# A change to a kernel

A Trainium2 kernel in raw Bass. Each change is traced through the code before it is run; then its result is given, and at the end why.

## The inputs

From the reference program:

~~~python
kernel_name = 'mk_adaln_ffn_d1_seqx_r8_3cc887'
~~~

The reference program's inputs, by name, type and shape:

~~~text
x: float32 [4, 256, 128]
cond_64: float32 [4, 64]
mask_BxS_bf1: bool [4, 256]
L0_cond_g_norm: float32 [128]
L0_cond_Wq: float32 [128, 1024]
L0_cond_Wkv: float32 [128, 128]
L0_cond_q_scale: float32 [64]
L0_cond_k_scale: float32 [64]
L0_cond_null_attn_bias: float32 [16]
L0_cond_w0: float32 [1, 128]
L0_cond_b0: float32 [128]
L0_cond_g0: float32 [128]
L0_cond_w1: float32 [128, 128]
L0_cond_b1: float32 [128]
L0_cond_g1: float32 [128]
L0_cond_w2: float32 [128, 16]
L0_cond_b2: float32 [16]
L0_cond_Wout: float32 [1024, 128]
L0_cond_g_out: float32 [128]
L0_ffn_n1_w: float32 [128]
L0_ffn_n2_w: float32 [128]
L0_ffn_wq: float32 [128, 128]
L0_ffn_wk: float32 [128, 128]
L0_ffn_wv: float32 [128, 128]
L0_ffn_wo: float32 [128, 128]
L0_ffn_qn_w: float32 [8]
L0_ffn_kn_w: float32 [8]
L0_ffn_gate_w: float32 [4, 128]
L0_ffn_e0_up: float32 [256, 128]
L0_ffn_e0_down: float32 [128, 256]
L0_ffn_e1_w1: float32 [256, 128]
L0_ffn_e1_w2: float32 [256, 128]
L0_ffn_e1_down: float32 [128, 256]
L0_ffn_e2_l1: float32 [256, 128]
L0_ffn_e2_l2: float32 [256, 256]
L0_ffn_e2_l3: float32 [256, 256]
L0_ffn_e2_l4: float32 [128, 256]
L0_ffn_e3_down: float32 [128, 128]
L0_ffn_e3_up: float32 [256, 128]
L0_ffn_e3_out: float32 [128, 256]
~~~

## The kernel

This version passes the check below. Parts that the changes do not touch are left out, as marked.

~~~python
from contextlib import ExitStack
import concourse.bass as bass
from concourse import mybir
F32 = mybir.dt.float32
BF16 = mybir.dt.bfloat16
U8 = mybir.dt.uint8
ALU = mybir.AluOpType
ACT = mybir.ActivationFunctionType
AX = mybir.AxisListType
P = 128
B, S, D = 4, 256, 128
T = S // P
H, DH = 16, 64
M = H // 2
HD = D // H
HID = 256
E = 4
SLOT = (0, 1, 0, 0, 1, 0)
PART_STEPS = 8
GATE_STEPS = 21
PROJECTED_AT = (0, 0, 3072, 1024)
OFF = 32
DN = D - OFF
KEYS = S + 1
GT = 3 * P
TW = GT + S
XS = 3 * P
EPS = 1.1920929e-07
FAR = 1e30
ROOM = 60.0
C_GN, C_N1, C_N2, C_QS, C_KS, C_NULL = range(6)
C_ALL = C_NULL + 1
R_GO, R_W0, R_B0, R_G0, R_B1, R_G1 = (D * i for i in range(6))
R_QS, R_KS = (6 * D + DH * i for i in range(2))
R_QN, R_KN = 6 * D + 2 * DH, 6 * D + 2 * DH + HD
R_ALL = R_KN + HD
A_KV, A_W1, A_W2 = 0, P, 2 * P
A_Q = A_W2 + H
A_O = A_Q + H * DH
A_ALL = A_O + M * D
W_QKV = 0
W_O = W_QKV + 3 * D
W_G = W_O + DN
# ... lines 44 to 51 left out
W_DN = W_U3 + HID
W_ALL = W_DN + E * 2 * DN
def adaln_ffn(nc, x_d, cols_d, rows_d, small_d, mask_d, wa_d, wb_d, out_d):
    with ExitStack() as ctx:
        def sb(name, shape, dt=F32):
            return ctx.enter_context(nc.sbuf_tensor(name, shape, dt))
        def ps(name, shape):
            return ctx.enter_context(nc.psum_tensor(name, shape, F32))
        def sem(name):
            return ctx.enter_context(nc.semaphore(name))
        table_d = nc.dram_tensor("bias_table", (H, TW), F32, kind="Internal").ap()
        zinv_d = nc.dram_tensor("softmax_inverse_sums", (B, P, S), F32, kind="Internal").ap()
# ... lines 64 to 69 left out
        wa = sb("wa", [P, A_ALL])
        wb = sb("wb", [P, W_ALL])
        ident = sb("ident", [P, P])
        sum_rows = sb("sum_rows", [P, 4, 32])
# ... lines 74 to 166 left out
        xfT = keys_space[:, 0:B * S].rearrange("p (b i) -> p b i", b=B)
        h0 = o_raw[:, 0:2, :]
        h1 = o_raw[:, 2:4, :]
        h2a = o_raw[:, 4:6, :]
        h2b = o_raw[:, 6:8, :]
        h2c = on[:, 0:2, :]
        h3a = on[:, 2, :]
        h3b = on[:, 3:5, :]
        th1 = on[:, 5:7, :]
        si1 = spread[:, 0:2, :]
        banks = ps("banks", [P, 4096])
        sc = banks[:, 0:2048]
        oa = banks[:, 2048:3072]
        tm = banks[:, 3072:4096]
        turned_bf = banks[:].bitcast(BF16)[:, 2048:4096]
        zb = tm[:, 0:512]
        mb = tm[:, 512:1024]
        hb2 = mb[:, 0:S]
        yo2 = zb[:, S:S + T * DN]
        names = """ld_x ld_cols ld_rows ld_small ld_mask ld_wa ld_wb
            consts zeroed cleared sums_cleared mask_ready shifts pos_ready
# ... lines 188 to 191 left out
            qk_chunk qk_x exp_done px_exp px_ready mult_done pv_done z_done o_evac
            zmax_done zinv_ready zinv_stored zinv_spread on_ready y_done y_parts y_stat y_var y_rstd y_norm x2_done
            r_stat r_var r_rstd h2_ready h2_turned hT2_ready qkv_done raw_ready sq2_ready s64_ready l64_ready r64_ready qkn_ready
            v2_done sq_x_ready p3_dve
            v2f_ready part_done parts_ready parts_turned operands2_ready qk2_chunk exp2_done pv2_done o2_evac o2_turned ao_ready ao_turned
            aoT_ready wo_done x3_done p4_dve
            f_stat f_var f_rstd f_ready f_turned xfT_ready gate_done lg_ready gate_w xs_ready gates
            gate_exp res_part u_done u_act silu_a h1_ready down_done stored""".split()
        s = {n: sem(n) for n in names}
        block = ctx.enter_context(nc.Block())
        def spread_from(dram, b, g, e):
            src = dram[b]
            return bass.AP(tensor=src.tensor, offset=src.offset + (2 * g + e) * S, ap=[[0, DH], [32 * S, 4], [1, S]])
        def tiles(a, b):
            return a[:, bass.ds(T * b, T)]
        def quarter(a, h):
            return a[:, 4 * h:4 * (h + 1)]
        def home(a, i):
            return a[:, T * (i % 2):T * (i % 2 + 1)]
        def slot(t):
            return banks[:, 1024 * (t % 3):1024 * (t % 3 + 1)]
        def halves(a, n):
            return a.rearrange("p (a c) -> p a c", a=n)
        @block.sync
        def _(sp):
            sp.dma_start(x[:], x_d.rearrange("(n p) d -> p n d", p=P)).then_inc(s["ld_x"], 16)
            sp.dma_start(rows[:], bass.AP(tensor=rows_d.tensor, offset=0, ap=[[0, P], [1, R_ALL]])).then_inc(s["ld_rows"], 16)
            sp.dma_start(cols[:], cols_d).then_inc(s["ld_cols"], 16)
            sp.dma_start(small[:], small_d).then_inc(s["ld_small"], 16)
            sp.dma_start(wa[:], wa_d).then_inc(s["ld_wa"], 16)
            sp.dma_start(mask_u8[:], mask_d).then_inc(s["ld_mask"], 16)
            sp.dma_start(wb[:], wb_d).then_inc(s["ld_wb"], 16)
            sp.wait_ge(s["table_ready"], 1)
            sp.dma_start(table_d, table[:]).then_inc(s["table_stored"], 16)
            sp.wait_ge(s["table_stored"], 16)
            for g in range(2):
                for e in range(2):
                    src = bass.AP(tensor=table_d.tensor, offset=(8 * g + e) * TW + 1, ap=[[1, P], [2 * TW, 4], [1, S]])
                    sp.dma_start(eb0[:, e, 4 * g:4 * g + 4], src).then_inc(s[f"windows_loaded_{g}"], 16)
            for e in range(2):
                for k in range(2):
                    src = bass.AP(tensor=table_d.tensor, offset=e * TW + P - 1, ap=[[2 * TW, 1], [2 * TW, M], [1, 1]])
                    sp.dma_start(ebx[k:k + 1, e, :, k:k + 1], src, allow_slow_non_contiguous=True).then_inc(s["bias_loaded"], 16)
# ... lines 235 to 248 left out
            with sp.Fori(0, B) as b:
                sp.wait_ge(s["res_part"], T * E * (b + 1))
                sp.dma_start(out_d.rearrange("(b n p) d -> p b n d", p=P, n=T)[:, b], tiles(x, b)).then_inc(s["stored"], 16)
            sp.wait_ge(s["stored"], 16 * B)
# ... lines 253 to 255 left out
            def step(ins):
                n[0] += 1
                ins.then_inc(s["zeroed"], 1)
                pool.wait_ge(s["zeroed"], n[0])
# ... lines 260 to 275 left out
            def rstd(var, eps, ve_, out, ready, done, count, base):
                pool.wait_ge(ready, base + 1)
                pool.tensor_tensor(ve_, var, eps[:, 0:var.shape[1]], ALU.add).then_inc(count, 1)
                pool.wait_ge(count, base + 1)
                pool.tensor_tensor(out, ve_, minus_half[:, 0:var.shape[1]], ALU.pow).then_inc(done, 1)
            def inverse_roots(ss, out, ready, i, done):
                pool.wait_ge(s[ready], i + 1)
                pool.tensor_tensor(out, ss, minus_half[:, 0:ss.shape[1]], ALU.pow).then_inc(s[done], 1)
            def query_roots(t):
                inverse_roots(qss[:, t], qin[:, t], "qss_ready", t, "qinv_ready")
            def later_windows(g):
                pool.wait_ge(s[f"windows_loaded_{g}"], 32)
                pool.tensor_copy(eb1[:, :, 4 * g:4 * g + 4], eb0[:, :, 4 * g:4 * g + 4, 0:P]).then_inc(s["windows_copied"], 1)
# ... lines 289 to 303 left out
            def last_normalised():
                b = B - 1
                pool.wait_ge(s["zinv_spread"], 64 * B)
                pool.wait_ge(s["o_evac"], 2 * B)
                pool.tensor_tensor(ob[b % 2][:], ob[b % 2][:], spread[:], ALU.mult).then_inc(s["on_ready"], 1)
            def rstd_of_y(b):
                rstd(mv[:, :, 1], ln_eps, ve[:], rs[:], s["y_stat"], s["y_rstd"], s["y_var"], b)
# ... lines 311 to 314 left out
            def group_rstd(i):
                rstd(sum_sq[:, 0:T], rms_eps, ve_rms[:, 0:T], rs_rms[:, 0:T], s["r_stat"], s["r_rstd"], s["r_var"], i)
            def values2_in_place(b):
                pool.wait_ge(s["v2_done"], b + 1)
                if b:
                    pool.wait_ge(s["pv2_done"], 2 * b)
                pool.tensor_copy(v2f[:, :, :, 0:HD], v2[:, b]).then_inc(s["v2f_ready"], 1)
# ... lines 322 to 339 left out
        def _(act):
            nc_ = nc.scalar
            def bias_tanh(layer):
                act.wait_ge(s["bias_tanh_in"], layer + 1)
                nc_.activation(ht, hb, ACT.Tanh, scale=0.5).then_inc(s["bias_tanh"], 1)
            def bias_table():
                act.wait_ge(s["bias_top"], 1)
                nc_.activation(table[:, P - 1:P - 1 + S], mb[0:H, S:2 * S], ACT.Exp, bias=top[:, 3:4])
                nc_.activation(null_row, zeros[0:H, :], ACT.Exp, bias=top[:, 0:1]).then_inc(s["table_ready"], 1)
            def keys_values_raw(b):
                act.wait_ge(s["kv_proj"], b + 1)
                nc_.copy(kvs[:, b, 0:P - 1], zb[:, 0:P - 1])
                nc_.copy(kvs[:, b, P:KEYS], zb[:, P:KEYS]).then_inc(s["kv_raw"], 1)
            def keys_values_tokens(b):
                act.wait_ge(s["kv_turned"], b + 1)
                nc_.copy(kvt[:, b].rearrange("p t c -> p (t c)"), zb[:, 0:XS]).then_inc(s["kvt_ready"], 1)
            def key_norms():
                act.wait_ge(s["kvt_ready"], B)
                nc_.activation(ksq, kvt[:].rearrange("p b t c -> p (b t) c")[:, :, 0:DH], ACT.Square).then_inc(s["ksq_ready"], 1)
            def key_roots():
                nc_.preload_act_table(ACT.Sqrt)
                act.wait_ge(s["kss_ready"], 1)
                nc_.activation(ksr[:], kss[:], ACT.Sqrt).then_inc(s["ksr_ready"], 1)
            def keys_out(b):
                act.wait_ge(s["k_turned"], b + 1)
                at = 512 * (b % 2)
                nc_.activation(kT[:, b], oa[:, at:at + 2 * P], ACT.Copy, scale=qk_scale[:, 0:1])
                for e in range(2):
                    r = slice(DH * e, DH * (e + 1))
                    last = nc_.activation(kx[r, b, e], oa[r, at + 2 * P:at + 2 * P + 2], ACT.Copy, scale=qk_scale[r, 0:1])
                last.then_inc(s["kt_ready"], 1)
            def query_squares(t):
                act.wait_ge(s["q_proj"], t + 1)
                if t > 1:
                    act.wait_ge(s["qss_raw"], t - 1)
                nc_.activation(qsq[t % 2], slot(t).rearrange("p (h d) -> p h d", h=H), ACT.Square).then_inc(s["qsq_ready"], 1)
            def queries_out(t):
                act.wait_ge(s["q_turned"], t + 1)
                b, i = divmod(t, T)
                nc_.copy(qt[:, b, :, P * i:P * (i + 1)], halves(tm, M)).then_inc(s["qt_ready"], 1)
            act.wait_ge(s["cleared"], 1)
# ... lines 381 to 416 left out
            def group_read(i):
                at = PROJECTED_AT[i]
                act.wait_ge(s["qkv_done"], i + 1)
                group = halves(banks[:, at:at + 512 * T], T)
                if i > 1:
                    act.wait_ge(s["qkn_ready"], i - 1)
                nc_.copy(home(qk_raw, i), group[:, :, 0:2 * D]).then_inc(s["raw_ready"], 1)
            def group_values(i):
                at = PROJECTED_AT[i]
                act.wait_ge(s["qkv_done"], i + 1)
                group = halves(banks[:, at:at + 512 * T], T)
                nc_.copy(v2[:, i].rearrange("p t h d -> p t (h d)"), group[:, :, 2 * D:3 * D]).then_inc(s["v2_done"], 1)
            def group_squares(i):
                act.wait_ge(s["raw_ready"], i + 1)
                if i:
                    act.wait_ge(s["s64_ready"], i)
                nc_.activation(sq2, home(qk_raw, i), ACT.Square).then_inc(s["sq2_ready"], 1)
            def group_roots(i):
                act.wait_ge(s["s64_ready"], i + 1)
                nc_.activation(home(l64, i), home(v64, i), ACT.Ln).then_inc(s["l64_ready"], 1)
                act.wait_ge(s["l64_ready"], i + 1)
                nc_.activation(home(r64, i), home(l64, i), ACT.Exp, scale=-0.5).then_inc(s["r64_ready"], 1)
            def weights(b, c):
                act.wait_ge(s["qk_chunk"], 6 * b + c + 1)
                if b:
                    act.wait_ge(s["z_done"], 2 * b - 1 + c // 3)
                k = c % 3 // 2
                nc_.activation(pb[c], sc[:, 1024 * (c % 2):1024 * (c % 2 + 1)], ACT.Exp,
                               bias=key_shift[:, b, k:k + 1]).then_inc(s["exp_done"], 1)
            def extra_weights(b):
                act.wait_ge(s["qk_x"], b + 1)
                if b:
                    act.wait_ge(s["z_done"], 2 * b)
                nc_.activation(px[0:2], mb[0:2, 0:32].rearrange("p (e m q) -> p e m q", e=2, m=M), ACT.Exp,
                               bias=key_shift[0:2, b, 2:3]).then_inc(s["px_exp"], 1)
            def evacuate(b, g):
                act.wait_ge(s["pv_done"], 2 * b + g + 1)
                if b > 1:
                    act.wait_ge(s["y_done"], b - 1)
                nc_.copy(ob[b % 2][:, 4 * g:4 * g + 4], halves(oa, 4)).then_inc(s["o_evac"], 1)
            weights(0, 0)
            weights(0, 1)
# ... lines 459 to 475 left out
            def chunk2(b, c):
                nc_.activation(pb[c], sc[:, 1024 * SLOT[c]:1024 * (SLOT[c] + 1)], ACT.Exp, bias=shift2[:, 3:4]).then_inc(s["exp2_done"], 1)
            def evacuate2(b, g):
                nc_.copy(o2s[:, g], oa[:, 512 * g:512 * (g + 1)]).then_inc(s["o2_evac"], 1)
            def turned(b):
                act.wait_ge(s["ao_turned"], b + 1)
                nc_.copy(aoT[:], tm[:, 0:S]).then_inc(s["aoT_ready"], 1)
# ... lines 483 to 550 left out
            act.wait_ge(s["qk2_chunk"], 23)
            chunk2(3, 4)
            act.wait_ge(s["qk2_chunk"], 24)
            chunk2(3, 5)
            def gate_exponential(h):
                act.wait_ge(s["gates"], GATE_STEPS * h + 7)
                nc_.activation(quarter(ga[2], h), quarter(lg, h), ACT.Exp).then_inc(s["gate_exp"], 1)
            act.wait_ge(s["pv2_done"], 7)
            act.wait_ge(s["o2_turned"], 3)
            evacuate2(3, 1)
            turned(2)
            act.wait_ge(s["pv2_done"], 8)
            evacuate2(3, 0)
            gate_exponential(0)
            def unit(b, n, out, func=ACT.Gelu, scale=1.0, width=512):
                act.wait_ge(s["u_done"], 8 * b + n + 1)
                src = sc[:, 512 * (n % 4):512 * (n % 4) + width]
                nc_.activation(out, src if width < 512 else halves(src, 2), func, scale=scale).then_inc(s["u_act"], 1)
            def first_units(b):
                unit(b, 0, h2a)
                unit(b, 1, h3a, width=S)
                act.wait_ge(s["down_done"], 2 * b)
                unit(b, 2, h0)
                unit(b, 3, h2b)
            def tanh_unit(b):
                unit(b, 4, th1, ACT.Tanh, 0.5)
            def last_units(b):
                unit(b, 6, h3b)
                unit(b, 7, h2c)
            nc_.preload_act_table(ACT.Gelu)
            first_units(0)
            tanh_unit(0)
            turned(B - 1)
            last_units(0)
            first_units(1)
            tanh_unit(1)
            last_units(1)
            nc_.preload_act_table(ACT.Exp)
            gate_exponential(1)
            nc_.preload_act_table(ACT.Gelu)
            with act.Fori(2, B) as b:
                first_units(b)
                tanh_unit(b)
                last_units(b)
        @block.vector
        def _(dve):
            v = nc.vector
            n = [0]
            def step(ins):
                n[0] += 1
                ins.then_inc(s["bias_dve"], 1)
                dve.wait_ge(s["bias_dve"], n[0])
            def row(r, width=D):
                return rows[:, r:r + width]
            def bias_stats():
                for t in range(T):
                    last = v.bn_stats(bst[:, t], hb[:, t])
                step(last)
                for t in range(T):
                    last = v.bn_aggr(bmv[:, t], bst[:, t])
                last.then_inc(s["bias_var"], 1)
            def bias_norm(layer, gain):
                dve.wait_ge(s["bias_rstd"], layer + 1)
                for t in range(T):
                    last = v.tensor_scalar(hb[:, t], hb[:, t], bmv[:, t, 0:1], brs[:, t:t + 1], ALU.subtract, ALU.mult)
                step(last)
                v.tensor_tensor(hb, hb, row(gain)[:, None, :].to_broadcast([P, T, D]), ALU.mult).then_inc(s["bias_tanh_in"], 1)
            def bias_silu(layer):
                dve.wait_ge(s["bias_tanh"], layer + 1)
                v.scalar_tensor_tensor(hb, ht, 1.0, hb, ALU.add, ALU.mult).then_inc(s["bias_turn_in"], 1)
            def bias_transposed(layer):
                dve.wait_ge(s["bias_turned"], layer + 1)
                v.tensor_scalar(hT[:], mb[:, 0:S], 0.5, None, ALU.mult).then_inc(s["bias_hT"], 1)
            def transposed(h):
                dve.wait_ge(s["xt_done"], h + 1)
                gain = cols[:, C_GN:C_GN + 1]
                src = halves(sc[:, 512 * h:512 * (h + 1)], T)
                dst = xk[:, T * h:T * (h + 1)]
                v.tensor_scalar(dst[:, :, 0:P - 1], src[:, :, P - 2::-1], gain, None, ALU.mult)
                v.tensor_scalar(dst[:, :, P:S], src[:, :, S - 2:P - 2:-1], gain, None, ALU.mult)
                v.tensor_scalar(dst[:, :, S:KEYS], src[:, :, S - 1:S], gain, None, ALU.mult)
                v.tensor_scalar(xb[:, T * h:T * (h + 1)], src, gain, None, ALU.mult).then_inc(s["xb_ready"], 1)
            def key_sums():
                dve.wait_ge(s["ksq_ready"], 1)
                part = kss[:].rearrange("p b t -> p (b t)")
                v.tensor_reduce(part[:, :, None], ksq, AX.X, ALU.add).then_inc(s["kss_raw"], 1)
                dve.wait_ge(s["kss_raw"], 1)
                v.tensor_scalar(part, part, 1e-24, None, ALU.max).then_inc(s["kss_ready"], 1)
            def keys_scaled():
                dve.wait_ge(s["ksr_ready"], 1)
                v.reciprocal(kin[:], ksr[:]).then_inc(s["kinv_ready"], 1)
                dve.wait_ge(s["kinv_ready"], 1)
                n = 3 * B
                v.tensor_tensor(kn, kvt[:].rearrange("p b t c -> p (b t) c")[:, :, None, 0:DH].to_broadcast([P, n, 2, DH]),
                                kin[:].rearrange("p b t -> p (b t)")[:, :, None, None].to_broadcast([P, n, 2, DH]), ALU.mult).then_inc(s["kn_ready"], 1)
            def query_sums(t):
                dve.wait_ge(s["qsq_ready"], t + 1)
                v.tensor_reduce(qss[:, t, :, None], qsq[t % 2], AX.X, ALU.add).then_inc(s["qss_raw"], 1)
                dve.wait_ge(s["qss_raw"], t + 1)
                v.tensor_scalar(qss[:, t], qss[:, t], 1e-24, None, ALU.max).then_inc(s["qss_ready"], 1)
            def queries_scaled(t):
                dve.wait_ge(s["qinv_ready"], t + 1)
                if t > 1:
                    dve.wait_ge(s["q_turned"], t - 1)
                v.tensor_tensor(qn[t % 2].rearrange("p (h d) -> p h d", h=H), slot(t).rearrange("p (h d) -> p h d", h=H),
                                qin[:, t, :, None].to_broadcast([P, H, DH]), ALU.mult).then_inc(s["qn_ready"], 1)
            def x_stats(h):
                for t in range(4 * h, 4 * (h + 1)):
                    last = v.bn_stats(st_x[:, t], x[:, t])
                last.then_inc(s["x_parts"], 1)
                dve.wait_ge(s["x_parts"], h + 1)
                for t in range(4 * h, 4 * (h + 1)):
                    last = v.bn_aggr(mv_x[:, t], st_x[:, t])
                last.then_inc(s["x_stat"], 1)
            def x_centred(h):
                dve.wait_ge(s["x_rstd"], h + 1)
                for t in range(4 * h, 4 * (h + 1)):
                    v.tensor_scalar(xc[:, t], x[:, t], mv_x[:, t, 0:1], rs_x[:, t:t + 1], ALU.subtract, ALU.mult).then_inc(s["xc_ready"], 1)
            def bias_first():
                dve.wait_ge(s["ld_rows"], 16)
                dve.wait_ge(s["pos_ready"], 1)
                for t in range(T):
                    last = v.scalar_tensor_tensor(hb[:, t], row(R_W0), pos[:, t:t + 1], row(R_B0), ALU.mult, ALU.add)
                step(last)
                bias_stats()
            def bias_second():
                dve.wait_ge(s["bias_mm1"], 1)
                step(v.tensor_tensor(hb, halves(mb[:, S:2 * S], T), row(R_B1)[:, None, :].to_broadcast([P, T, D]), ALU.add))
                bias_stats()
            def bias_maximum():
                dve.wait_ge(s["ld_small"], 16)
                dve.wait_ge(s["bias_mm2"], 1)
                v.tensor_reduce(top[:, 0:1], mb[0:H, S:2 * S], AX.X, ALU.max)
                step(v.tensor_tensor(top[:, 1:2], small[:, 1:2], small[:, 0:1], ALU.subtract))
                step(v.tensor_tensor(top[:, 2:3], top[:, 0:1], top[:, 1:2], ALU.max))
                v.tensor_scalar(top[:, 3:4], top[:, 2:3], -1.0, None, ALU.mult)
                v.tensor_tensor(top[:, 0:1], top[:, 1:2], top[:, 2:3], ALU.subtract).then_inc(s["bias_top"], 1)
            def shifts():
                dve.wait_ge(s["ld_mask"], 16)
                v.tensor_copy(mask[:], mask_u8[:]).then_inc(s["mask_ready"], 1)
                for sh, (rq, rk, width), bound in ((shift1, (R_QS, R_KS, DH), 8.0), (shift2, (R_QN, R_KN, HD), HD ** 0.5)):
                    for i, r in enumerate((rq, rk)):
                        last = v.tensor_reduce(sh[:, i:i + 1], row(r, width), AX.X, ALU.max, apply_absolute_value=True)
                    step(last)
# ... lines 695 to 742 left out
            def square_sums(first, n, stat):
                part = x2[:, first:first + n]
                v.tensor_tensor(sq_x[:, 0:n], part, part, ALU.mult).then_inc(s["sq_x_ready"], 1)
                n_sq[0] += 1
                dve.wait_ge(s["sq_x_ready"], n_sq[0])
                v.tensor_reduce(sum_sq[:, 0:n, None], sq_x[:, 0:n], AX.X, ALU.add).then_inc(stat, 1)
            def over_rms(first, n, ready):
                v.tensor_tensor(xc[:, first:first + n], x2[:, first:first + n], rs_rms[:, 0:n, None].to_broadcast([P, n, D]),
                                ALU.mult).then_inc(ready, 1)
            def group_sums(i):
                dve.wait_ge(s["x2_done"], i + 1)
                square_sums(T * i, T, s["r_stat"])
            def group_scaled(i):
                dve.wait_ge(s["r_rstd"], i + 1)
                over_rms(T * i, T, s["h2_ready"])
            def group_gain(i):
                dve.wait_ge(s["h2_turned"], i + 1)
                v.tensor_scalar(hT2[:, S * (i % 2):S * (i % 2 + 1)], hb2, cols[:, C_N1:C_N1 + 1], D ** 0.5, ALU.mult, ALU.mult).then_inc(s["hT2_ready"], 1)
            def group_head_sums(i):
                dve.wait_ge(s["sq2_ready"], i + 1)
                v.tensor_reduce(home(s64, i), sq2.rearrange("p t (h d) -> p t h d", d=HD), AX.X, ALU.add).then_inc(s["p3_dve"], 1)
                dve.wait_ge(s["p3_dve"], 4 * i + 1)
                v.tensor_scalar(home(v64, i), home(s64, i), 1.0 / HD, EPS, ALU.mult, ALU.add).then_inc(s["s64_ready"], 1)
# ... lines 766 to 780 left out
            def weigh(b, c):
                g, k = divmod(c, 3)
                dve.wait_ge(s["exp_done"], 6 * b + c + 1)
                if k < 2:
                    p, w = pb[c].rearrange("p (e m i) -> p e m i", e=2, m=2), eb0[:, :, 4 * g + 2 * k:4 * g + 2 * k + 2]
                else:
                    p, w = pb[c].rearrange("p (e m i) -> p e m i", e=2, m=4), eb1[:, :, 4 * g:4 * g + 4]
                v.tensor_tensor(p, p, w, ALU.mult).then_inc(s["mult_done"], 1)
            def weigh_extra(b):
                dve.wait_ge(s["px_exp"], b + 1)
                v.tensor_tensor(px[0:2], px[0:2], ebx[:], ALU.mult).then_inc(s["px_ready"], 1)
            def normalised(b):
                dve.wait_ge(s["zinv_spread"], 64 * (b + 1))
                dve.wait_ge(s["o_evac"], 2 * (b + 1))
                v.tensor_tensor(ob[b % 2][:], ob[b % 2][:], spread[:], ALU.mult).then_inc(s["on_ready"], 1)
            def inverse_sums(b):
                dve.wait_ge(s["z_done"], 2 * b + 2)
                v.tensor_scalar(zmx[:], zb[:, 0:S], 1e-37, None, ALU.max).then_inc(s["zmax_done"], 1)
                dve.wait_ge(s["zmax_done"], b + 1)
                if b:
                    dve.wait_ge(s["zinv_stored"], 16 * b)
                v.reciprocal(zin[:], zmx[:]).then_inc(s["zinv_ready"], 1)
            def stats_y(b):
                dve.wait_ge(s["y_done"], b + 1)
                for t in range(T):
                    last = v.bn_stats(st[:, t], mb[:, S + D * t:S + D * (t + 1)])
                last.then_inc(s["y_parts"], 1)
                dve.wait_ge(s["consts"], 1)
                dve.wait_ge(s["y_parts"], b + 1)
                for t in range(T):
                    last = v.bn_aggr(mv[:, t], st[:, t])
                last.then_inc(s["y_stat"], 1)
            def scaled_y(b):
                dve.wait_ge(s["y_rstd"], b + 1)
                for t in range(T):
                    last = v.tensor_scalar(yn[:, t], mb[:, S + D * t:S + D * (t + 1)], mv[:, t, 0:1], rs[:, t:t + 1], ALU.subtract, ALU.mult)
                last.then_inc(s["y_norm"], 1)
                dve.wait_ge(s["y_norm"], b + 1)
                v.tensor_tensor(tiles(x2, b), yn[:], row(R_GO)[:, None, :].to_broadcast([P, T, D]), ALU.mult).then_inc(s["x2_done"], 1)
            def norm_y(b):
                stats_y(b)
                scaled_y(b)
            def split(b):
# ... lines 824 to 826 left out
                def part(ins):
                    ins.then_inc(s["part_done"], 1)
                    n[0] += 1
                    return n[0]
                def after(i):
                    dve.wait_ge(s["part_done"], PART_STEPS * b + i)
                def times(a, n):
                    return a[:, :, None, :].to_broadcast([P, T * H, n, HD])
                dve.wait_ge(s["parts_turned"], 2 * b)
                k_scaled = part(v.tensor_tensor(kg, k, gain2[:, None, :].to_broadcast([P, T * H, HD]), ALU.mult))
# ... lines 837 to 852 left out
            def operands_out(b, g):
                dve.wait_ge(s["parts_turned"], 2 * b + g + 1)
                v.tensor_copy(qkT2[:, :, 4 * g:4 * g + 4], turned_bf.rearrange("p (w m i) -> p w m i", w=2, m=4)).then_inc(s["operands2_ready"], 1)
            def weighted_outputs(b):
                dve.wait_ge(s["o2_turned"], b + 1)
                view = tm.rearrange("p (n r k) -> p n r k", n=2 * 4, r=4)
                v.reciprocal(rz2[:], view[:, :, :, HD:HD + 1]).then_inc(s["p4_dve"], 1)
                dve.wait_ge(s["p4_dve"], b + 2)
                v.tensor_tensor(ao[:].rearrange("p t (g r d) -> p (t g) r d", g=4, r=4), view[:, :, :, 0:HD],
                                rz2[:].to_broadcast([P, 2 * 4, 4, HD]), ALU.mult).then_inc(s["ao_ready"], 1)
            def add_attention(b):
                dve.wait_ge(s["wo_done"], b + 1)
                v.tensor_tensor(tiles(x2, b)[:, :, OFF:D], tiles(x2, b)[:, :, OFF:D],
                                halves(yo2, T), ALU.add).then_inc(s["x3_done"], 1)
            weigh(0, 0)
            weigh(0, 1)
# ... lines 869 to 880 left out
            def weigh_with_group(b, i):
                stats_y(i)
                weigh(b, 2)
                scaled_y(i)
                group_sums(i)
                weigh(b, 3)
                group_scaled(i)
                weigh(b, 4)
                group_gain(i)
                weigh(b, 5)
# ... lines 891 to 928 left out
            split(3)
            weighted_outputs(1)
            operands_out(3, 0)
            operands_out(3, 1)
            add_attention(1)
            def gate_norm(h):
                dve.wait_ge(s["x3_done"], 2 * h + 2)
                square_sums(4 * h, 4, s["f_stat"])
                dve.wait_ge(s["f_rstd"], h + 1)
                over_rms(4 * h, 4, s["f_ready"])
            def gate_gain(h, turned):
                dve.wait_ge(s["f_turned"], h + 1)
                v.tensor_scalar(xfT[:, 2 * h:2 * h + 2], halves(turned, 2), cols[:, C_N2:C_N2 + 1], D ** 0.5, ALU.mult, ALU.mult).then_inc(s["xfT_ready"], 1)
            def gate_logits(h, logits):
                dve.wait_ge(s["gate_done"], h + 1)
                v.tensor_copy(quarter(lg, h), halves(logits, 4)).then_inc(s["lg_ready"], 1)
            def silu_expert(b):
                dve.wait_ge(s["u_act"], 7 * b + 5)
                v.scalar_tensor_tensor(si1, th1, 1.0, halves(sc[:, 0:512], 2), ALU.add, ALU.mult).then_inc(s["silu_a"], 1)
                dve.wait_ge(s["silu_a"], b + 1)
                dve.wait_ge(s["u_done"], 8 * b + 6)
                dve.wait_ge(s["down_done"], 2 * b)
                v.tensor_tensor(h1, si1, halves(sc[:, 512:1024], 2), ALU.mult).then_inc(s["h1_ready"], 1)
            m = [0]
            def gate(ins):
                m[0] += 1
                ins.then_inc(s["gates"], 1)
                dve.wait_ge(s["gates"], m[0])
            NT = 4
            def gate_inputs(h):
                dve.wait_ge(s["lg_ready"], h + 1)
                clean, num, _, _, _, isn = (quarter(t, h) for t in ga)
                logits, top1 = quarter(lg, h), quarter(g1[0], h)
                gate(v.tensor_scalar(num, logits, 3.4028235e38, -3.4028235e38, ALU.min, ALU.max))
                gate(v.tensor_tensor(isn.bitcast(mybir.dt.int32), logits, logits, ALU.is_equal))
                gate(v.memset(clean, 0.0))
                gate(v.copy_predicated(clean, isn.bitcast(mybir.dt.int32), num))
                gate(v.tensor_reduce(top1, clean, AX.X, ALU.max))
                gate(v.tensor_tensor(num, clean, top1[:, :, None].to_broadcast([P, NT, E]), ALU.subtract))
                gate(v.tensor_copy(logits, num))
            def gate_weights(h):
                dve.wait_ge(s["gate_exp"], h + 1)
                clean, num, prob, sel, share, _ = (quarter(t, h) for t in ga)
                total, whole, inverse = (quarter(g1[i], h) for i in range(3))
                above, equal, first = (quarter(t, h) for t in gc)
                gate(v.tensor_reduce(whole, prob, AX.X, ALU.add))
                gate(v.reciprocal(inverse, whole))
                gate(v.tensor_tensor(sel, prob, inverse[:, :, None].to_broadcast([P, NT, E]), ALU.mult))
                mine = sel[:, :, :, None].to_broadcast([P, NT, E, E])
                other = sel[:, :, None, :].to_broadcast([P, NT, E, E])
                before = tri[:, None, :, :].to_broadcast([P, NT, E, E])
                gate(v.tensor_tensor(above, other, mine, ALU.is_gt))
                gate(v.tensor_tensor(equal, other, mine, ALU.is_equal))
                gate(v.tensor_tensor(first, equal, before, ALU.mult))
                gate(v.tensor_tensor(equal, above, first, ALU.add))
                gate(v.tensor_reduce(num, equal, AX.X, ALU.add))
                gate(v.scalar_tensor_tensor(clean, num, 2.0, sel, ALU.is_lt, ALU.mult))
                gate(v.tensor_reduce(total, clean, AX.X, ALU.add))
                gate(v.tensor_scalar(whole, total, 1e-8, None, ALU.add))
                gate(v.reciprocal(inverse, whole))
                gate(v.tensor_tensor(share, clean, inverse[:, :, None].to_broadcast([P, NT, E]), ALU.mult))
                gate(v.tensor_scalar(share[:, :, 1:2], share[:, :, 1:2], 0.5, None, ALU.mult))
                assert m[0] == GATE_STEPS * (h + 1)
            wts = ga[4]
            def add_experts(b):
                for t in range(T):
                    dve.wait_ge(s["down_done"], 2 * b + t + 1)
                    for i in range(E):
                        dst = x[:, T * b + t, OFF:D]
                        last = v.scalar_tensor_tensor(dst, oa[:, 512 * t + DN * i:512 * t + DN * (i + 1)],
                                                      wts[:, T * b + t, i:i + 1], dst, ALU.mult, ALU.add)
                        last.then_inc(s["res_part"], 1)
                        dve.wait_ge(s["res_part"], T * E * b + E * t + i + 1)
            gate_norm(0)
            weighted_outputs(2)
            gate_gain(0, sc[:, 1024:1536])
            gate_logits(0, sc[:, 1536:1536 + 4 * E])
            gate_inputs(0)
            add_attention(2)
            gate_weights(0)
            weighted_outputs(3)
            silu_expert(0)
            add_attention(3)
            gate_norm(1)
            dve.wait_ge(s["xs_ready"], 1)
            add_experts(0)
            gate_gain(1, zb)
            silu_expert(1)
            gate_logits(1, mb[:, 0:4 * E])
            gate_inputs(1)
            add_experts(1)
            gate_weights(1)
            dve.wait_ge(s["xs_ready"], 2)
            with dve.Fori(2, B) as b:
# ... lines 1023 to 1025 left out
        def _(pe):
            mm, turn = nc.tensor.matmul, nc.tensor.transpose
            def bias_turn(layer):
                pe.wait_ge(s["bias_turn_in"], layer + 1)
                for t in range(T):
                    last = turn(mb[:, D * t:D * (t + 1)], hb[:, t], ident[:])
                last.then_inc(s["bias_turned"], 1)
            def keys_values(b):
                pe.wait_ge(s["xb_ready"], b // 2 + 1)
                if b:
                    pe.wait_ge(s["kvt_ready"], b)
                mm(zb[:, 0:KEYS], wa[:, A_KV:A_KV + 2 * DH], xk[:, b], start=True, stop=True).then_inc(s["kv_proj"], 1)
            def turn_keys_values(b):
                pe.wait_ge(s["kv_raw"], b + 1)
                for t, first in enumerate((0, P, S - 1)):
                    last = turn(zb[:, P * t:P * (t + 1)], kvs[:, b, first:first + P], ident[:])
                last.then_inc(s["kv_turned"], 1)
            def turn_keys(b):
                if b < 2:
                    pe.wait_ge(s["kn_ready"], 1)
                    pe.wait_ge(s["qn_ready"], 6)
                else:
                    pe.wait_ge(s["kt_ready"], b - 1)
                for t in range(3):
                    last = turn(oa[:, 512 * (b % 2) + P * t:512 * (b % 2) + P * (t + 1)], kn[:, 3 * b + t].rearrange("p e d -> p (e d)"), ident[:])
                last.then_inc(s["k_turned"], 1)
            def queries(t):
                b, i = divmod(t, T)
                if t > 2:
                    pe.wait_ge(s["qn_ready"], t - 2)
                for k in range(2):
                    last = mm(slot(t)[:, 512 * k:512 * (k + 1)], xb[:, b, P * i:P * (i + 1)], wa[:, A_Q + 512 * k:A_Q + 512 * (k + 1)], start=True, stop=True)
                last.then_inc(s["q_proj"], 1)
            def turn_queries(t):
                pe.wait_ge(s["qn_ready"], t + 1)
                if t:
                    pe.wait_ge(s["qt_ready"], t)
                else:
                    pe.wait_ge(s["table_ready"], 1)
                for m in range(M):
                    last = turn(tm[:, P * m:P * (m + 1)], qn[t % 2][:, P * m:P * (m + 1)], ident[:])
                last.then_inc(s["q_turned"], 1)
# ... lines 1068 to 1078 left out
            for t in range(T):
                last = mm(mb[:, S + D * t:S + D * (t + 1)], hT[:, P * t:P * (t + 1)], wa[:, A_W1:A_W1 + D], start=True, stop=True)
            last.then_inc(s["bias_mm1"], 1)
            pe.wait_ge(s["xb_ready"], 2)
# ... lines 1083 to 1092 left out
            pe.wait_ge(s["bias_hT"], 2)
            mm(mb[0:H, S:2 * S], wa[:, A_W2:A_W2 + H], hT[:], start=True, stop=True).then_inc(s["bias_mm2"], 1)
            turn_keys_values(3)
            queries(3)
# ... lines 1097 to 1109 left out
            def scores(b, c):
                g, k = divmod(c, 3)
                if 6 * b + c < 2:
                    pe.wait_ge(s["qn_ready"], 2 * B - 1 + c)
                else:
                    pe.wait_ge(s["exp_done"], 6 * b + c - 1)
                for e in range(2):
# ... lines 1117 to 1122 left out
                    out = sc[:, 1024 * (c % 2) + 512 * e:1024 * (c % 2) + 512 * (e + 1)]
                    last = mm(out.rearrange("p (m i) -> p m i", m=rhs.shape[1]), lhs, rhs, start=True, stop=True)
                last.then_inc(s["qk_chunk"], 1)
            def extra_scores(b):
                if b > 2:
                    pe.wait_ge(s["y_norm"], b - 2)
                elif b == 0:
                    pe.wait_ge(s["qt_ready"], 2 * B)
                for e in range(2):
                    last = mm(mb[0:2, 16 * e:16 * (e + 1)].rearrange("p (m q) -> p m q", q=2), kx[:, b, e],
                              qt[:, b, :, P - 1:S:P], start=True, stop=True)
                last.then_inc(s["qk_x"], 1)
            def values(b, g):
# ... lines 1136 to 1142 left out
                for k in range(2):
                    for part in range(3):
                        for e in range(2):
                            out = oa[DH * e:DH * (e + 1), 512 * k:512 * (k + 1)]
                            by_pair = out.rearrange("p (m i) -> p m i", m=2)
                            if part == 0:
# ... lines 1149 to 1151 left out
                            else:
                                out, rhs = by_pair[:, :, P - 1:S:P], px[:, e, 4 * g + 2 * k:4 * g + 2 * k + 2]
                            last = mm(out, vn[:, b, part], rhs, start=(part == 0), stop=(part == 2))
                last.then_inc(s["pv_done"], 1)
            def sums(b, g):
                if g == 0 and b:
                    pe.wait_ge(s["zmax_done"], b)
                elif g == 0:
                    pe.wait_ge(s["qt_ready"], 2 * B)
                late = pb[3 * g + 2].rearrange("p (e m i) -> p e m i", e=2, m=4)
                for e in range(2):
                    for part in range(3):
                        for r in range(4):
# ... lines 1165 to 1169 left out
                            else:
                                out, rhs = out[:, P - 1:S:P], px[:, e, 4 * g + r]
                            last = mm(out, sum_rows[:, 2 * g + e], rhs, start=(g == 0 and e == 0 and part == 0),
                                      stop=(g == 1 and e == 1 and part == 2), skip_group_check=True)
                last.then_inc(s["z_done"], 1)
            def out_product(b):
                pe.wait_ge(s["on_ready"], b + 1)
                for t in range(T):
                    for m in range(M):
                        last = mm(mb[:, S + D * t:S + D * (t + 1)], ob[b % 2][:, m, P * t:P * (t + 1)],
                                  wa[:, A_O + D * m:A_O + D * (m + 1)], start=(m == 0), stop=(m == M - 1))
                last.then_inc(s["y_done"], 1)
            def turn2(i):
                pe.wait_ge(s["h2_ready"], i + 1)
                for t in range(T):
                    last = turn(hb2[:, D * t:D * (t + 1)], xc[:, T * i + t], ident[:])
                last.then_inc(s["h2_turned"], 1)
            def project2(i):
                at = PROJECTED_AT[i]
                pe.wait_ge(s["hT2_ready"], i + 1)
                for t in range(T):
                    last = mm(banks[:, at + 512 * t:at + 512 * t + 3 * D], hT2[:, S * (i % 2) + P * t:S * (i % 2) + P * (t + 1)],
                              wb[:, W_QKV:W_QKV + 3 * D], start=True, stop=True)
                last.then_inc(s["qkv_done"], 1)
            pe.wait_ge(s["qt_ready"], T)
# ... lines 1195 to 1199 left out
            def turn_parts(b, g):
                pe.wait_ge(s["parts_ready"], b + 1)
                for w in range(2):
                    by_token = parts[:, w].rearrange("p (t h) s d -> p t (h s d)", t=T)
                    for m in range(4):
                        for t in range(T):
                            at = 1024 * w + S * m + P * t
                            last = turn(turned_bf[:, at:at + P], by_token[:, t, P * (4 * g + m):P * (4 * g + m + 1)], ident_bf[:])
                last.then_inc(s["parts_turned"], 1)
# ... lines 1209 to 1245 left out
            def turn_outputs(b):
                pe.wait_ge(s["o2_evac"], 2 * (b + 1))
                if b:
                    pe.wait_ge(s["x3_done"], b)
                for t in range(T):
                    for k in range(4):
                        last = turn(tm[:, 512 * t + P * k:512 * t + P * (k + 1)], o2s[:, k // 2, S * (k % 2) + P * t:S * (k % 2) + P * (t + 1)], ident[:])
                last.then_inc(s["o2_turned"], 1)
            def turn_back(b):
                pe.wait_ge(s["ao_ready"], b + 1)
                for t in range(T):
                    last = turn(tm[:, P * t:P * (t + 1)], ao[:, t], ident[:])
                last.then_inc(s["ao_turned"], 1)
            def out_product2(b):
                pe.wait_ge(s["aoT_ready"], b + 1)
                for t in range(T):
                    last = mm(yo2[:, DN * t:DN * (t + 1)], aoT[:, P * t:P * (t + 1)], wb[:, W_O:W_O + DN], start=True, stop=True)
                last.then_inc(s["wo_done"], 1)
            def attend_with_group(b, i):
                scores(b, 2)
                scores(b, 3)
                scores(b, 4)
                values(b, 0)
                scores(b, 5)
                turn2(i)
                sums(b, 0)
                pe.wait_ge(s["ld_wb"], 16)
                pe.wait_ge(s["exp_done"], 6 * b + 5)
                project2(i)
# ... lines 1275 to 1397 left out
            def gate_turns(h, turned):
                pe.wait_ge(s["f_ready"], h + 1)
                for t in range(4):
                    last = turn(turned[:, D * t:D * (t + 1)], xc[:, 4 * h + t], ident[:])
                last.then_inc(s["f_turned"], 1)
            def gate_logits(h, logits):
                pe.wait_ge(s["xfT_ready"], h + 1)
                for t in range(4):
                    last = mm(logits[:, E * t:E * (t + 1)], xfT[:, 2 * h + t // 2, P * (t % 2):P * (t % 2 + 1)], wb[:, W_G:W_G + E],
                              start=True, stop=True)
                last.then_inc(s["gate_done"], 1)
# ... lines 1409 to 1417 left out
            def layer(n, w, src, outs=2):
                chunks = len(src)
                for o in range(outs):
                    for i, part in enumerate(src):
                        last = mm(sc[:, 512 * (n % 4) + S * o:512 * (n % 4) + S * (o + 1)],
                                  wb[:, w + HID * i + P * o:w + HID * i + P * (o + 1)], part, start=(i == 0), stop=(i == chunks - 1))
                last.then_inc(s["u_done"], 1)
            def layer_0(b):
                pe.wait_ge(s["silu_a"], b)
                layer(0, W_L1, [xfT[:, b]])
            def layer_1(b):
                pe.wait_ge(s["h1_ready"], b)
                layer(1, W_D3, [xfT[:, b]], 1)
            def layer_2(b):
                pe.wait_ge(s["u_act"], 7 * b)
                layer(2, W_E0, [xfT[:, b]])
            def layer_3(b):
                pe.wait_ge(s["u_act"], 7 * b + 1)
                layer(3, W_L2, [h2a[:, 0], h2a[:, 1]])
            def layer_4(b):
                layer(4, W_E11, [xfT[:, b]])
            def layer_5(b):
                pe.wait_ge(s["u_act"], 7 * b + 2)
                layer(5, W_E12, [xfT[:, b]])
            def layer_6(b):
                pe.wait_ge(s["u_act"], 7 * b + 3)
                layer(6, W_U3, [h3a])
            def layer_7(b):
                pe.wait_ge(s["u_act"], 7 * b + 4)
                layer(7, W_L3, [h2b[:, 0], h2b[:, 1]])
            def first_layers(b):
                layer_0(b)
                layer_1(b)
                layer_2(b)
                layer_3(b)
            def last_layers(b):
                layer_4(b)
                layer_5(b)
                layer_6(b)
                layer_7(b)
            def down(b):
                pe.wait_ge(s["h1_ready"], b + 1)
                pe.wait_ge(s["u_act"], 7 * b + 6)
                pe.wait_ge(s["res_part"], T * E * b)
                for t in range(T):
                    for i, h in ((0, h0), (1, h1), (3, h3b), (2, h2c)):
                        if t == 0 and i == 2:
                            pe.wait_ge(s["u_act"], 7 * b + 7)
                        for k in range(2):
                            w = W_DN + (2 * i + k) * DN
                            last = mm(oa[:, 512 * t + DN * i:512 * t + DN * (i + 1)], h[:, k, P * t:P * (t + 1)], wb[:, w:w + DN],
                                      start=(k == 0), stop=(k == 1))
                    last.then_inc(s["down_done"], 1)
            layer_0(0)
            layer_1(0)
            turn_outputs(3)
            layer_2(0)
            pe.wait_ge(s["lg_ready"], 1)
            layer_3(0)
            layer_4(0)
            turn_back(3)
            layer_5(0)
            layer_6(0)
            out_product2(3)
            layer_7(0)
            down(0)
            first_layers(1)
            gate_turns(1, zb)
            last_layers(1)
            gate_logits(1, mb[:, 0:4 * E])
            down(1)
            with pe.Fori(2, B) as b:
                first_layers(b)
                last_layers(b)
                down(b)
def kernel(**a):
    import numpy as np
    from concourse import bacc
    from concourse.bass_utils import run_bass_kernel_spmd
    a = {k: np.asarray(v) for k, v in a.items()}
    c = {k[len("L0_cond_"):]: v for k, v in a.items() if k.startswith("L0_cond_")}
    f = {k[len("L0_ffn_"):]: v for k, v in a.items() if k.startswith("L0_ffn_")}
    cond = a["cond_64"]
    def chunks(w):
        return np.concatenate([w[i:i + P] for i in range(0, w.shape[0], P)], axis=1)
    cols = np.stack([c["g_norm"], f["n1_w"], f["n2_w"], np.tile(c["q_scale"], 2), np.tile(c["k_scale"], 2),
                     np.concatenate([cond[0], cond[1]])], axis=1)
    rows = np.concatenate([c["g_out"], c["w0"][0], c["b0"], c["g0"], c["b1"], c["g1"], c["q_scale"], c["k_scale"],
                           f["qn_w"], f["kn_w"]])[None]
    wa = np.concatenate([c["Wkv"], c["w1"], c["w2"], c["Wq"], chunks(c["Wout"])], axis=1)
    downs = [chunks(f[n][OFF:].T) for n in ("e0_down", "e1_down", "e2_l4", "e3_out")]
    wb = np.concatenate([f["wq"].T, f["wk"].T, f["wv"].T, f["wo"][OFF:].T, f["gate_w"].T, f["e0_up"].T, f["e1_w1"].T,
                         f["e1_w2"].T, f["e2_l1"].T, chunks(f["e2_l2"].T), chunks(f["e2_l3"].T), f["e3_down"].T,
                         f["e3_up"].T] + downs, axis=1)
    assert wa.shape[1] == A_ALL and wb.shape[1] == W_ALL and rows.shape[1] == R_ALL
    told = a["mask_BxS_bf1"]
    mask = np.zeros((P, B, 3), told.dtype)
# ... lines 1515 to 1518 left out
    arrays = {"x": a["x"].reshape(B * S, D), "cols": cols, "rows": rows, "small": np.stack([c["b2"], c["null_attn_bias"]], axis=1),
              "mask": mask, "wa": wa, "wb": wb}
    arrays = {f"in_{k}": np.ascontiguousarray(v) for k, v in arrays.items()}
    nc = bacc.Bacc("TRN2", target_bir_lowering=False, num_devices=1)
    ins = [nc.dram_tensor(k, v.shape, mybir.dt.from_np(v.dtype), kind="ExternalInput").ap() for k, v in arrays.items()]
    out = nc.dram_tensor("out", (B * S, D), F32, kind="ExternalOutput").ap()
    adaln_ffn(nc, *ins, out)
    r = run_bass_kernel_spmd(nc, [arrays], core_ids=[0])
    return r.results[0]["out"].reshape(B, S, D)
~~~

## The check

Each version is built for the chip and then run in the instruction-level simulator with its race detector on. The run must end, and the outputs must be finite and agree with the reference within bounds. A version can fail by a data race, a semaphore race, a deadlock, NaN or inf, wrong values, a read of memory that it has not written, or a refusal by the build. The simulator fills memory that was never written with NaN and refuses most reads of bytes that still belong to an earlier tile.

## Change 1, to the kernel above

~~~diff
--- before.py
+++ after.py
@@ -210,6 +210,8 @@
             return a[:, T * (i % 2):T * (i % 2 + 1)]
         def slot(t):
             return banks[:, 1024 * (t % 3):1024 * (t % 3 + 1)]
+        def expert_sums(t, n):
+            return banks[:, 2048 + 1024 * t + 512 * n:2048 + 1024 * t + 512 * (n + 1)]
         def halves(a, n):
             return a.rearrange("p (a c) -> p a c", a=n)
         @block.sync
@@ -569,7 +571,7 @@
             def first_units(b):
                 unit(b, 0, h2a)
                 unit(b, 1, h3a, width=S)
-                act.wait_ge(s["down_done"], 2 * b)
+                act.wait_ge(s["down_done"], 2 * T * b)
                 unit(b, 2, h0)
                 unit(b, 3, h2b)
             def tanh_unit(b):
@@ -947,7 +949,7 @@
                 v.scalar_tensor_tensor(si1, th1, 1.0, halves(sc[:, 0:512], 2), ALU.add, ALU.mult).then_inc(s["silu_a"], 1)
                 dve.wait_ge(s["silu_a"], b + 1)
                 dve.wait_ge(s["u_done"], 8 * b + 6)
-                dve.wait_ge(s["down_done"], 2 * b)
+                dve.wait_ge(s["down_done"], 2 * T * b)
                 v.tensor_tensor(h1, si1, halves(sc[:, 512:1024], 2), ALU.mult).then_inc(s["h1_ready"], 1)
             m = [0]
             def gate(ins):
@@ -992,13 +994,15 @@
             wts = ga[4]
             def add_experts(b):
                 for t in range(T):
-                    dve.wait_ge(s["down_done"], 2 * b + t + 1)
-                    for i in range(E):
+                    for k, i in enumerate((0, 1, 3, 2)):
+                        n, j = divmod(k, 2)
+                        if j == 0:
+                            dve.wait_ge(s["down_done"], 2 * T * b + 2 * t + n + 1)
                         dst = x[:, T * b + t, OFF:D]
-                        last = v.scalar_tensor_tensor(dst, oa[:, 512 * t + DN * i:512 * t + DN * (i + 1)],
+                        last = v.scalar_tensor_tensor(dst, expert_sums(t, n)[:, DN * j:DN * (j + 1)],
                                                       wts[:, T * b + t, i:i + 1], dst, ALU.mult, ALU.add)
                         last.then_inc(s["res_part"], 1)
-                        dve.wait_ge(s["res_part"], T * E * b + E * t + i + 1)
+                        dve.wait_ge(s["res_part"], T * E * b + E * t + k + 1)
             gate_norm(0)
             weighted_outputs(2)
             gate_gain(0, sc[:, 1024:1536])
@@ -1460,14 +1464,15 @@
                 pe.wait_ge(s["u_act"], 7 * b + 6)
                 pe.wait_ge(s["res_part"], T * E * b)
                 for t in range(T):
-                    for i, h in ((0, h0), (1, h1), (3, h3b), (2, h2c)):
-                        if t == 0 and i == 2:
-                            pe.wait_ge(s["u_act"], 7 * b + 7)
-                        for k in range(2):
-                            w = W_DN + (2 * i + k) * DN
-                            last = mm(oa[:, 512 * t + DN * i:512 * t + DN * (i + 1)], h[:, k, P * t:P * (t + 1)], wb[:, w:w + DN],
-                                      start=(k == 0), stop=(k == 1))
-                    last.then_inc(s["down_done"], 1)
+                    for n, pair in enumerate((((0, h0), (1, h1)), ((3, h3b), (2, h2c)))):
+                        for j, (i, h) in enumerate(pair):
+                            if t == 0 and i == 2:
+                                pe.wait_ge(s["u_act"], 7 * b + 7)
+                            for k in range(2):
+                                w = W_DN + (2 * i + k) * DN
+                                last = mm(expert_sums(t, n)[:, DN * j:DN * (j + 1)], h[:, k, P * t:P * (t + 1)], wb[:, w:w + DN],
+                                          start=(k == 0), stop=(k == 1))
+                        last.then_inc(s["down_done"], 1)
             layer_0(0)
             layer_1(0)
             turn_outputs(3)
@@ -1482,9 +1487,11 @@
             layer_7(0)
             down(0)
             first_layers(1)
+            pe.wait_ge(s["res_part"], T * E)
             gate_turns(1, zb)
             last_layers(1)
             gate_logits(1, mb[:, 0:4 * E])
+            pe.wait_ge(s["lg_ready"], 2)
             down(1)
             with pe.Fori(2, B) as b:
                 first_layers(b)
~~~

### Trace

1. The diff, hunk by hunk.
- New helper `expert_sums(t, n)`: columns 2048 + 1024t + 512n of `banks`, 512 wide. (0,0) is bank 4, (0,1) bank 5, (1,0) bank 6, (1,1) bank 7.
- ACT `first_units`: the `down_done` threshold goes from 2b to 2·T·b.
- DVE `silu_expert`: the same threshold change.
- DVE `add_experts`: experts are taken in order 0, 1, 3, 2, sources are in `expert_sums`, there is one `down_done` wait per pair, and `res_part` counts by k.
- PE `down`: one pair per bank, one `down_done` increment per pair.
- PE main line: new waits `res_part >= T * E` before `gate_turns(1, zb)` and `lg_ready >= 2` before `down(1)`.

2. Indices and shapes. With t=1, n=1 the last column is 2048+1024+512+512 = 4096, the end of `banks`. A pair fills DN·2 = 96·2 = 192 columns, 96 for each j. Every matmul output stays in one bank and runs over 128 partitions. DVE has one PSUM tensor input, `expert_sums(...)`; `dst` is SBUF and the scalar is `wts`. These are legal.

3. Does each DVE read find the expert it names? PE pair 0 is (0,h0),(1,h1); pair 1 is (3,h3b),(2,h2c). DVE k=0..3 gives i=0,1,3,2 with (n,j)=(0,0),(0,1),(1,0),(1,1). Expert 3 is at j=0 of n=1 in both, expert 2 at j=1. `W_DN + (2 * i + k) * DN` still goes by i. The mapping holds, and only the fp32 addition order changes.

4. Accumulation bits. In one bank, j=0 runs `start=True` then `stop=True`, and only then does j=1 start. By the Trainium skill's PSUM page a `first_mm` matmul clears bits over the whole bank, not data. The j=0 sum is already complete, so nothing is lost.

5. Count of `down_done`. Each `down` now increments T·2 = 4 times. After `down(0)`: 4, after `down(1)`: 8, at the end 16. DVE for b=0 waits for 1, 2, 3, 4; for b=1 for 5, 6, 7, 8; for b=3, t=1, n=1 for 12+2+1+1 = 16. `first_units(1)` and `silu_expert(1)` wait for 4, meaning all of `down(0)` has finished reading h0 and h1. The thresholds 0, 4, 8, 12 fit.

6. Count of `res_part`. Eight per b. Waits are 8b+4t+k+1: b=0, t=1, k=3 gives 8; b=3 gives 32. Sync waits T·E·(b+1), which is 8, 16, 24, 32. `down(b)` waits 8b, so banks 4 to 7 have been read before block b overwrites them. This covers b=1, 2, 3; at b=0 the wait is for zero and orders nothing.

7. Do the new PE waits close a cycle? After `first_layers(1)` PE waits for `res_part` 8. DVE reaches `add_experts(0)` through `add_attention(3)`, `gate_norm(1)` and `xs_ready`; it needs `down_done` 1 to 4, already issued by `down(0)`, and does not need `f_turned` 2. `gate_norm(1)` needs Pool's `f_rstd` and PE's earlier `wo_done`. `first_layers(1)` itself needs `silu_a` 1, `h1_ready` 1, `u_act` 7 and 8; `unit(1,0)` needs only `u_done` 9 from `layer_0(1)`. No cycle is visible.

8. The wait for `lg_ready` 2 before `down(1)`. DVE does `gate_gain(1)`, `silu_expert(1)`, `gate_logits(1)`. These need `f_turned` 2, `u_act` 7+5 = 12, `u_done` 14, `down_done` 4 and `gate_done` 2; `u_act` 12 comes from ACT's `tanh_unit(1)`, which waits for PE's `layer_4(1)`, and the others come from PE work before the wait or from `down(0)`. It is met. It also closes the write of bank 7 by `down(1)` against the copy of `mb[:, 0:16]`.

9. Bank 6 around `gate_turns(1, zb)`. `down(0)` leaves expert sums in `zb[:, 0:192]`. The turns overwrite them, but only after `res_part` 8, when all of `add_experts(0)` has completed. Then `gate_gain(1, zb)` reads bank 6 and increments `xfT_ready`, which PE's `gate_logits(1)` awaits before `down(1)`. Closed.

10. First trip of `down`, t=1, which now enters banks 6 and 7. Who used them last? `turn_outputs(3)` writes all of `tm`; `weighted_outputs(3)` reads it on DVE and increments `ao_ready` to 4, awaited by `turn_back(3)`. That closes bank 7. In bank 6, `turn_back(3)` writes `tm[:, 0:256]`; ACT's `turned(3)` reads it, and `out_product2(3)` waits `aoT_ready` 4. Closed as well.

11. The last reader of bank 6 remains. `out_product2(3)` writes `yo2`, which is `zb[:, 256:448]`, and increments `wo_done` to 4. DVE's `add_attention(3)` waits `wo_done` 4, reads `halves(yo2, T)` and increments `x3_done` to 4. Is that read ordered before `down(0)` writes `expert_sums(1, 0)`, which is `zb[:, 0:192]`?

12. PE order after `out_product2(3)` is `layer_7(0)`, `down(0)`. Waits: `u_act` 4, `h1_ready` 1, `u_act` 6, `res_part` 0, `u_act` 7. `h1_ready` 1 comes from `silu_expert(0)`, which stands before `add_attention(3)` on DVE, so it says nothing of the later read. For `u_act` 7, ACT runs `first_units(0)`, `tanh_unit(0)`, `turned(3)`, `last_units(0)`, waiting on `u_done`, `ao_turned` and `down_done` 0, with no `x3_done`. The first PE wait that depends on a later DVE step is `res_part` 8, after `down(0)`. So nothing orders the read against the write.

13. The columns are disjoint: 256 to 447 read, 0 to 191 written. The Trainium skill's PSUM page says a TensorE write and a VectorE read of one bank and quadrant collide even at disjoint columns, so the guard must be by bank. Both accesses span 128 partitions. The old `down(0)` wrote only `oa`, banks 4 and 5, so the missing `x3_done` wait did not matter.

14. Does the time between them help? All t=0 matmuls and the Gelu of unit 7 lie before the t=1 write, so the read will usually be over. That is a likely timing, not an order; a slower DVE meets the collision. The kernel elsewhere guards disjoint columns of a bank: `extra_scores` writes `mb[0:2, 0:32]` and waits `y_norm`, which tracks reads of `mb[:, S:2S]`.

15. Banks 4 and 5 in `down(0)`. `evacuate2(3, 0)` on ACT reads `oa` before unit 0, and `evacuate2(3, 1)` is earlier still; `turn_outputs(3)` waits `o2_evac` 8. Closed.

16. Weighing. Mapping, counts, bits and the two added waits hold, and no deadlock shows. The one fault is in the first trip: PE's write of bank 6 in `down(0)`, t=1, n=0, against DVE's `add_attention(3)` read of the same bank, with no semaphore path between them. The bytes do not overlap, so values would remain right in the likely timing. The forecast is a reported PSUM bank race, with doubt only over whether the detector judges by bank and ordering or by overlap in bytes or time.

Verdict before the run: it fails with a data race (chance of passing: 24 in 100).

### Result

The version failed with a data race.

~~~text
PsumBankConflict: PSUM bank conflict (core 0): PE WRITE(banks) and the earlier DVE READ(banks) both use PSUM bank 6, partitions 0-31, and nothing orders them: the earlier instruction is DVE instruction #296 and engine PE is only synchronized with DVE instructions through #295.
Prior Instruction I-1213 : DVE TensorTensor wait:S[wo_done]>=4 out=[dt.float32@x2_set+800:[[1024, 128], [128, 2], [1, 96]]] in=[dt.float32@x2_set+800:[[1024, 128], [128, 2], [1, 96]], dt.float32@banks_set+3328:[[4096, 128], [1, 192]]] op=AluOpType.add  update:S[x3_done]++1
Current Instruction I-2740 :  PE Matmult out=[dt.float32@banks_set+3072:[[4096, 128], [1, 96]]] in=[dt.float32@wb_set+2916:[[3684, 128], [1, 96]], dt.float32@o_raw_set+128:[[2048, 128], [1, 128]]] start_tensor_calc=True stop_tensor_calc=False tile_size=(128, 128) tile_position=(0, 0) 
~~~

## Trying a fix

Step 12 found this fault. The earlier DVE instruction #296 is `add_attention(3)`, reading `banks` from column 3328 and raising `x3_done`; the current PE instruction is `down(0)` at t=1, n=0, writing from 3072, both in bank 6. PE has seen DVE only through #295.

~~~diff
--- before.py
+++ after.py
@@ -1486,4 +1486,5 @@
             out_product2(3)
             layer_7(0)
+            pe.wait_ge(s["x3_done"], B)
             down(0)
             first_layers(1)
~~~

`x3_done` reaches `B` = 4 only with `add_attention(3)`, so its read of bank 6 ends before any matmul of `down(0)`. That DVE step needs `wo_done` 4, `u_act` 5 and `u_done` 6, all supplied without `down(0)`, so no cycle forms. Later trips are held by `res_part` and `lg_ready`. The remaining doubt is a second bank conflict hidden behind this one. Chance of passing: 88 in 100.

The patched version passed the check.

The pass confirms that the wait on `x3_done` cures the conflict and uncovers no second fault; the patched version was not run on a chip. It orders more than the fault needs: the t = 0 matmuls of `down(0)`, which write banks 4 and 5, now await `add_attention(3)` too. A wait inside `down`, ahead of the t = 1 matmuls, would leave them free of it. That `x3_done` stands at 3 just before `add_attention(3)` rests in part on the call of `add_attention(0)`, which is among the lines left out. All of the change stays.

## Why change 1 failed

The rule goes by bank and quadrant: by the Trainium skill's PSUM page, a TensorE write and a VectorE read in one bank and quadrant conflict even at disjoint columns. Before the change `down` wrote only banks 4 and 5, so the read of bank 6 needed no guard against it. A chip can be harmed: if the accesses meet in time, the page gives `PSUM_COLLISION` and mostly wrong data for the reader. Whether they would meet was not tested.

The trace in hindsight. Steps 11 to 13 decided it: the last reader of bank 6, the missing `x3_done` wait, and the rule by bank. Recounted, these hold: four `down_done` increments per block to 16, eight `res_part` increments to 32, and `u_act` 12 and `u_done` 14 in `silu_expert(1)`.

The failing run settles the doubt of step 16: the detector does not need bytes to overlap, and it asks for an order. The patched version keeps the mapping, the counts and the two added PE waits, and its pass supports steps 3 to 9, though no run tested either of those waits alone. Step 14's remark that the read "will usually be over" is a guess about timing, not run.

To carry over. When a change spreads matmul outputs into further PSUM banks, list the last read or write of each new bank by every other engine in the quadrants to be written, disjoint columns included, and find a path of waits from its completion to the first new write, especially on a first trip whose loop wait is for zero.
